# A change to a kernel

A Trainium2 kernel in raw Bass. Each change is traced through the code before it is run; then its result is given, and at the end why.

## The inputs

From the reference program:

~~~python
kernel_name = 'mk_vit_tower_d1_tok_img768_r4_e5d518'
~~~

The reference program's inputs, by name, type and shape:

~~~text
x: float32 [16, 2, 128, 128]
L0_tok_proj_w: float32 [192, 512]
L0_tok_proj_b: float32 [192]
L0_tok_pos_emb: float32 [1, 64, 192]
L0_attn_in_proj_w: float32 [768, 192]
L0_attn_conv_w: float32 [384, 1, 4]
L0_attn_conv_b: float32 [384]
L0_attn_x_proj_w: float32 [80, 384]
L0_attn_dt_proj_w: float32 [384, 48]
L0_attn_dt_proj_b: float32 [384]
L0_attn_A_log: float32 [384, 16]
L0_attn_D: float32 [384]
L0_attn_out_proj_w: float32 [192, 384]
L0_attn_alpha: float32 [384]
L0_attn_feature_gating: float32 [384]
L0_ffn_gate_w: float32 [8, 192]
L0_ffn_w1: float32 [8, 512, 192]
L0_ffn_w2: float32 [8, 192, 512]
L0_ffn_w3: float32 [8, 512, 192]
L0_ffn_ws1: float32 [512, 192]
L0_ffn_ws2: float32 [192, 512]
L0_ffn_ws3: float32 [512, 192]
~~~

## The kernel

This version passes the check below. Parts that the changes do not touch are left out, as marked.

~~~python
import numpy as np
import concourse.bass as bass
import concourse.mybir as mybir
from concourse.alu_op_type import AluOpType as ALU
from contextlib import ExitStack
F32 = mybir.dt.float32
F32R = mybir.dt.float32r
I32 = mybir.dt.int32
U32 = mybir.dt.uint32
ACT = mybir.ActivationFunctionType
AX = mybir.AxisListType
B, C_IN, IMG, PATCH = 16, 2, 128, 16
S = (IMG // PATCH) ** 2
D = 192
DA, DB = 128, D - 128
PD = C_IN * PATCH * PATCH
PK = PD // 128
T = B * S
TT = T // 128
G = 2
GT = T // G
GB = B // G
TPG = TT // G
I = 384
IC = I // 128
N = 16
R = 48
K = 4
NQ = 4
NB = N // NQ
PAIRS = TPG // 2
SLICES = NB * PAIRS
UNIT = 2 * NQ * 128
UNITS = G * IC * SLICES
ROW_B, ROW_C, XP = 64, 96, 112
SLOTS, DBUF = 4, 3
STAGED = 3
POOL_SLICES = 5
E = 8
HID = 512
HC = HID // 128
SLOT_TILES = (2 * T + E * 127) // 128
TILES = TT + SLOT_TILES
ROW = 2 * DA + 4
FIRST_EXPERT, WEIGHT, TOKEN = 2 * DA, 2 * DA + 1, 2 * DA + 3
EPS = 1e-5
PARAMS = K + 1 + 1 + N + 1 + 1 + 1
P_CW, P_CB, P_DTB, P_A, P_D, P_ALPHA, P_FG = 0, K, K + 1, K + 2, K + 2 + N, K + 3 + N, K + 4 + N
def program(nc, xT_d, projT_d, projb_d, pos_d, inT_d, par_d, xpT_d, dtT_d, outT_d, gateT_d, w13T_d, w2T_d, out_d):
    ctx = ExitStack()
    with ctx:
        def sb(name, shape, dt=F32):
            return ctx.enter_context(nc.sbuf_tensor(name, shape, dt))
        def sem(name):
            return ctx.enter_context(nc.semaphore(name))
        c_d = nc.dram_tensor("c_scratch", [G, NB, TPG, NQ, 128], F32).ap()
        rows_d = nc.dram_tensor("rows_scratch", [SLOT_TILES * 128, ROW], F32).ap()
# ... lines 58 to 78 left out
        LATE = 37376
# ... lines 80 to 103 left out
        ysb = place("ysb", [128, 2, D])
# ... lines 105 to 118 left out
        ident = sb("ident", [128, 128])
        ones = sb("ones", [128, 128])
        before = sb("before", [128, 128])
# ... lines 122 to 126 left out
        h0 = sb("h0", [128, TT, D])
        xn = sb("xn", [128, TT, ROW])
# ... lines 129 to 132 left out
        xnT = sb("xnT", [128, 2, T])
# ... lines 134 to 136 left out
        lg = place("lg", [128, TT, E + 2])
        sc = place("sc", [128, TT, E + 2])
        red = place("red", [128, 4, TT])
# ... lines 140 to 150 left out
        posf = place("posf", [128, 2, TT])
        pos_i = place("pos_i", [128, 2, TT], I32)
# ... lines 153 to 169 left out
        ps = ctx.enter_context(nc.psum_tensor("ps", [128, 8, 512], F32))
# ... lines 171 to 179 left out
        low_ok = sem("low_ok")
# ... lines 181 to 188 left out
        rstd_ok = sem("rstd_ok")
        xn_ok = sem("xn_ok")
        ends_ok = sem("ends_ok")
        xn_tr = sem("xn_tr")
        xnT_ok = sem("xnT_ok")
        in_mm = sem("in_mm")
        pads_ok = sem("pads_ok")
# ... lines 196 to 224 left out
        yT_ok = sem("yT_ok")
# ... lines 226 to 233 left out
        lg_ok = sem("lg_ok")
        top_ok = sem("top_ok")
# ... lines 236 to 239 left out
        pos_ok = sem("pos_ok")
# ... lines 241 to 244 left out
        x_high_ok = sem("x_high_ok")
# ... lines 246 to 251 left out
        hT_ok = sem("hT_ok")
        down_mm = sem("down_mm")
        ysb_ok = sem("ysb_ok")
        y_st = [sem(f"y_st{r}") for r in range(2)]
        info_ld = sem("info_ld")
        slots_ok = sem("slots_ok")
        token_ok = sem("token_ok")
# ... lines 259 to 261 left out
        def pair_bank(p):
            return ps[:, 2 * p + 1, 0:2 * D].rearrange("p (q d) -> p q d", q=2)
        def with_output_bank(t):
            return ps[:, FBANK, 0:D] if t < TPG else pair_bank((t - TPG) // 2)[:, t % 2, :]
        ORDER = [(0, 0), (0, 1), (0, 2), (1, 0), (1, 1), (1, 2), (0, 3), (0, 4), (0, 5), (1, 3), (1, 4), (1, 5)]
        PROJ_BANK = [4, 5, 6, 7, 4, 5, 5, 6, 7, 7, 7, 7]
        YBANK, FBANK = 6, 7
# ... lines 269 to 277 left out
        sum_v = out_d.rearrange("(s p) d -> s p d", p=128)
        HALVES = [(0, 0), (0, 1), (8, 0), (1, 0), (2, 0), (2, 1), (3, 0), (3, 1), (4, 1), (1, 1), (4, 0), (5, 0),
                  (5, 1), (6, 0), (6, 1), (7, 0), (7, 1), (8, 1)]
        IN_SCAN, BY_POOL = 2, 5
        ENDS = [v for v in range(len(HALVES)) if HALVES[v][1]]
        def converted_at(s):
            first = CONVERTED + 2 * (s - FIRST_STEP)
            return range(first, min(first + 2, len(HALVES)))
        def low_at(s):
            first = BY_POOL + 1 + 2 * (s - FIRST_STEP)
            return range(first, min(first + 2, len(HALVES)))
        def high_part(act, v):
            e, half = HALVES[v]
            act.wait_ge(raw_ld[v], 16 * (1 + half))
            if half == 0:
                act.activation(w13[:, e, 0, :], w13_raw[e][:, 0, :], ACT.Copy).then_inc(high_ok, 1)
                return
            slot = ENDS.index(v) % STAGED
            if ENDS.index(v) >= STAGED:
                act.wait_ge(low_ok, ENDS[ENDS.index(v) - STAGED] + 1)
            act.activation(ends_high[DB:, slot, :], w13_raw[e][DB:, 1, :], ACT.Copy)
            act.activation(w13[0:DB, e, 2, :], w13_raw[e][0:DB, 1, :], ACT.Copy).then_inc(high_ok, 1)
        def low_part(eng, v):
            e, half = HALVES[v]
            eng.wait_ge(high_ok, v + 1)
            wait(eng, low_ok, v)
            rows, high = (slice(DB, 128), ends_high[DB:, ENDS.index(v) % STAGED, :].bitcast(F32)) if half else (
                slice(0, 128), w13[:, e, 0, :].bitcast(F32))
            eng.tensor_tensor(w13[rows, e, 1 + half, :], w13_raw[e][rows, half, :], high,
                              ALU.subtract).then_inc(low_ok, 1)
        def wait(eng, signal, count):
            if not isinstance(count, int) or count > 0:
                eng.wait_ge(signal, count)
        def early_x(s):
            if s < 2:
                return ps[:, YBANK:FBANK + 1, 128 * s:128 * (s + 1)]
            return xnT[:, :, 128 * s:128 * (s + 1)]
        block = ctx.enter_context(nc.Block())
        FIRST_STEP, CONVERTED = 2, 10
        LOOP_START = TT + 5
        assert (TILES - 2 - LOOP_START) % 2 == 0
        def stage_loop(eng, parts, between):
            def step(s, r, ends):
                for lag, part in parts:
                    if not ends or 0 <= s + lag < TILES:
                        part(s + lag, (r + lag) % 2)
            for s in range(FIRST_STEP, LOOP_START):
                between(s)
                step(s, s % 2, True)
            with eng.Fori(0, (TILES - 2 - LOOP_START) // 2) as j:
                for s in range(LOOP_START, LOOP_START + 2):
                    step(j * 2 + s, s % 2, False)
            for s in range(TILES - 2, TILES + 1):
                step(s, s % 2, True)
        @block.sync
        def _(sp):
# ... lines 334 to 368 left out
            LAST = UNITS - SLICES
# ... lines 370 to 407 left out
            load_half(17)
            sp.wait_ge(cs_ok, UNITS - 2)
            for e in range(5, E + 1):
                load_w2(e)
            def load_rows(n, r):
                wait(sp, xs_tr, n - 1)
                sp.dma_start(xs[:, r, :], rows_v[n][:, 0:2 * DA]).then_inc(xs_ld[r], 16)
            def store_shared(n):
                sp.wait_ge(ysb_ok, n + 1)
                sp.dma_start(sum_v[n], ysb[:, n % 2, :]).then_inc(y_st[n % 2], 16)
            EARLY = TT // 2 + 1
            for n in range(EARLY):
                store_shared(n)
            sp.wait_ge(scat_st, 16 * 2 * TT)
            for n in range(2):
                load_rows(n, n)
            sp.dma_start(info[:, :, :], rows_v[:, :, 2 * DA:].rearrange("s p d -> p s d")).then_inc(info_ld, 16)
            for n in range(EARLY, TT - 1):
                store_shared(n)
            for n in range(2, 4):
                load_rows(n, n % 2)
            store_shared(TT - 1)
            load_rows(4, 0)
            with sp.Fori(0, (SLOT_TILES - 5) // 2) as j:
                for n in range(5, 7):
                    load_rows(j * 2 + n, n % 2)
            sp.wait_ge(sum_st, 16 * SLOT_TILES)
        def inverse_deviation(pool, chain, n):
            pool.wait_ge(aggr_ok, n + 1)
            sl = slice(TPG * (n % G), TPG * (n % G) + TPG)
            if n == G:
                pool.tensor_scalar(negmean[:, :], mv[:, sl, 0], -1.0, None, ALU.mult)
            chain(pool.tensor_scalar(veps[:, sl], mv[:, sl, 1], EPS, 1.0, ALU.add, ALU.mult))
            pool.tensor_tensor(rstd[:, sl], veps[:, sl], neghalf[:, :], ALU.pow).then_inc(rstd_ok, 1)
# ... lines 442 to 455 left out
        def _(pool):
            link = [0]
            def chain(ins):
                link[0] += 1
                ins.then_inc(pool_c, 1)
                pool.wait_ge(pool_c, link[0])
# ... lines 462 to 485 left out
            for n in range(UNITS):
# ... lines 487 to 493 left out
                if n == 42:
                    inverse_deviation(pool, chain, G)
            pool.wait_ge(cs_ok, UNITS)
            for v in range(IN_SCAN, BY_POOL):
                low_part(pool, v)
            pool.wait_ge(low_ok, BY_POOL)
            inverse_deviation(pool, chain, G + 1)
            pool.wait_ge(pos_ok, 1)
            for t in range(TT):
                for k in range(2):
                    pool.indirect_dma_start(
                        out=rows_d, out_offset=bass.IndirectOffsetOnAxis(ap=pos_i[:, k, t:t + 1], axis=0),
                        in_=xn[:, t, :], in_offset=None).then_inc(scat_st, 16)
            def add_result(n, s, r):
                pool.tensor_copy(token_r[:, r:r + 1], token[:, n]).then_inc(token_ok, 1)
                pool.wait_ge(ysb_ok, s + 1)
                wait(pool, sum_st, s * 16 + 16 * -TT)
                pool.wait_ge(token_ok, s + (1 - TT))
                pool.sem_inc(add_start, 1)
                pool.indirect_dma_start(
                    out=out_d, out_offset=bass.IndirectOffsetOnAxis(ap=token_r[:, r:r + 1], axis=0),
                    in_=ysb[:, r, :], in_offset=None, compute_op=ALU.add).then_inc(sum_st, 16)
            pool.wait_ge(slots_ok, 1)
            for r in range(2):
                pool.wait_ge(y_st[r], 16 * TT // 2)
            add_result(slice(0, 1), TT, 0)
            with pool.Fori(0, SLOT_TILES // 2) as j:
                for n in range(1, 3):
                    add_result(bass.ds(j * 2 + n, 1), j * 2 + (n + TT), n % 2)
        def transposed_to_sbuf(act, n):
            g = n % G
            act.wait_ge(xn_tr, n + 1)
            banks, end = ((2, 3), DB) if n < G else ((4 if n > G else YBANK, FBANK), 128)
            act.activation(xnT[:, 0, g * GT:(g + 1) * GT], ps[:, banks[0], :], ACT.Copy).then_inc(xnT_ok, 1)
            if n <= G:
                act.activation(xnT[0:end, 1, g * GT:(g + 1) * GT], ps[0:end, banks[1], :], ACT.Copy).then_inc(xnT_ok, 1)
            if n >= G:
                act.wait_ge(xnT_ok, 2 * (n + 1))
        @block.scalar
        def _(act):
            link = [0]
            def chain(ins):
                link[0] += 1
                ins.then_inc(act_c, 1)
                act.wait_ge(act_c, link[0])
# ... lines 539 to 610 left out
            def y_transposed(z):
                act.wait_ge(nsum_mm, SLICES * (z + 1))
                if z >= 2:
                    act.wait_ge(ysum_mm, z - 1)
                act.activation(yT(z), summed_banks(z), ACT.Copy).then_inc(yT_ok, 1)
# ... lines 616 to 681 left out
            for t in range(TPG):
                last = act.activation(xn[:, t, 0:D], xn[:, t, 0:D], ACT.Copy, scale=rstd[:, t:t + 1]).then_inc(xn_ok, 1)
            act.wait_ge(xn_ok, TPG * (G + 1))
            act.activation(xn[:, 0:TPG, D:2 * DA], xn[:, 0:TPG, DA:D], ACT.Copy).then_inc(ends_ok, 1)
            for v in (3, 4):
                high_part(act, v)
            transposed_to_sbuf(act, G)
            def x_high(s, r):
                wait(act, up_c, s - 1)
                if isinstance(s, int) and s < TT:
                    source = early_x(s)
                else:
                    act.wait_ge(xs_tr, s + (1 - TT))
                    source = ps[:, 4, 0:256].rearrange("p (k n) -> p k n", k=2)
                act.activation(xs_high[:, r, :, :], source, ACT.Copy).then_inc(x_high_ok, 1)
            def silu(s, r):
                act.wait_ge(up_a, s + 1)
                wait(act, hm_ok, s - 1)
                act.activation(sa[:, r, :], ps[:, r, :], ACT.Silu).then_inc(sa_ok, 1)
            def h_copy(s, r):
                act.wait_ge(hm_tr, s + 1)
                act.activation(hT[:, r, :, :], ps[:, 5, :].rearrange("p (c n) -> p c n", c=HC),
                               ACT.Copy).then_inc(hT_ok, 1)
            def between(s):
                for v in converted_at(s):
                    high_part(act, v)
            x_high(0, 0)
            x_high(1, 1)
            act.preload_act_table_set("silu_and_others")
            for v in (5, 6):
                high_part(act, v)
            act.wait_ge(dbu_mm, UNITS)
            y_transposed(G * IC - 1)
            high_part(act, 7)
            silu(0, 0)
            high_part(act, 8)
            x_high(2, 0)
            silu(1, 1)
            high_part(act, 9)
            h_copy(0, 0)
            transposed_to_sbuf(act, G + 1)
            x_high(3, 1)
            act.preload_act_table_set("natural_log_exp_and_others")
            act.wait_ge(lmax_ok, 1)
            act.activation(sc[:, :, :], lg[:, :, :], ACT.Exp).then_inc(lexp_ok, 1)
            silu(2, 0)
            h_copy(1, 1)
            stage_loop(act, [(1, silu), (2, x_high), (0, h_copy)], between)
        @block.vector
        def _(dve):
            link = [0]
            def chain(ins):
                link[0] += 1
                ins.then_inc(dve_c, 1)
                dve.wait_ge(dve_c, link[0])
# ... lines 737 to 755 left out
            def normed(n):
                dve.wait_ge(rstd_ok, n + 1)
                for t in range(TPG * (n % G), TPG * (n % G) + TPG):
                    dve.tensor_scalar(xn[:, t, 0:D], h0[:, t, :], mv[:, t, 0:1], rstd[:, t:t + 1],
                                      ALU.subtract, ALU.mult).then_inc(xn_ok, 1)
                if n >= G:
                    dve.wait_ge(xn_ok, TPG * (n + 1))
                    tiles = slice(TPG * (n % G), TPG * (n % G) + TPG)
                    dve.tensor_copy(xn[:, tiles, D:2 * DA], xn[:, tiles, DA:D]).then_inc(ends_ok, 1)
            dve.memset(hp[:, :, :, :, 0:K - 1].rearrange("p g i b s -> p (g i b) s"), 0.0).then_inc(pads_ok, 1)
            dve.wait_ge(ld_pos, 48)
            chain(dve.tensor_tensor(posb[:, :], posb[:, :], projb[:, :], ALU.add))
# ... lines 768 to 828 left out
            def gated_sum(z):
                g, i = z // IC, z % IC
                dve.wait_ge(ysum_mm, z + 1)
                dve.wait_ge(gate_ok, g + 1)
                dve.tensor_tensor(sg[:, g, i, :], ps[:, YBANK, :], sg[:, g, i, :], ALU.mult).then_inc(y_ok, 1)
# ... lines 834 to 859 left out
            def second_rows():
                for p in range(2):
                    pair_with_output(p)
                for t in range(TPG, TT):
                    dve.wait_ge(h1_ok, TPG + (t - TPG) // 2 + 1)
                    last = dve.bn_stats(stats[:, t, :], h0[:, t, :])
                chain(last)
                for t in range(TPG, TT):
                    last = dve.bn_aggr(mv[:, t, :], stats[:, t, :])
                last.then_inc(aggr_ok, 1)
            def read_logits(g):
                dve.wait_ge(lg_mm, g + 1)
                tiles = slice(TPG * g, TPG * (g + 1))
                dve.tensor_copy(lg[:, tiles, 0:E], ps[:, 4, 0:TPG * E].rearrange("p (t e) -> p t e", t=TPG)
                                ).then_inc(lg_ok, 1)
            def largest(g):
                dve.wait_ge(lg_ok, g + 1)
                for t in range(TPG * g, TPG * (g + 1)):
                    last = dve.max(m8[:, t, :], lg[:, t, 0:E])
                last.then_inc(top_ok, 1)
            def largest_at(g):
                dve.wait_ge(top_ok, g + 1)
                for t in range(TPG * g, TPG * (g + 1)):
                    last = dve.max_index(ix[:, t, :], m8[:, t, :], lg[:, t, 0:E])
                chain(last)
            def shifted_logits():
                chain(dve.tensor_copy(lg[:, :, E:E + 2], m8[:, :, 0:2]))
                dve.tensor_tensor(lg[:, :, :], lg[:, :, :], m8[:, :, 0:1].to_broadcast([128, TT, E + 2]),
                                  ALU.subtract).then_inc(lmax_ok, 1)
            def one_hots():
                chain(dve.tensor_copy(ixf[:, :, :], ix[:, :, 0:2].rearrange("p t k -> p k t")))
                chain(dve.tensor_tensor(
                    hot[:, :, :, :].rearrange("p k t e -> p (k t) e"),
                    iota[:, 0:E].unsqueeze(1).to_broadcast([128, 2 * TT, E]),
                    ixf[:, :, :].rearrange("p k t -> p (k t)").unsqueeze(2).to_broadcast([128, 2 * TT, E]),
                    ALU.is_equal))
                chain(dve.tensor_tensor(msum[:, :, 1:].rearrange("p e t -> p t e"), hot[:, 0, :, :], hot[:, 1, :, :],
                                        ALU.add))
                dve.tensor_tensor_scan(mcum[:, :, :].rearrange("p e t -> p (e t)"),
                                       same_expert[:, :, :].rearrange("p e t -> p (e t)"),
                                       msum[:, :, :].rearrange("p e t -> p (e t)"), 0.0,
                                       ALU.mult, ALU.add).then_inc(mcum_ok, 1)
            def token_weights():
                dve.wait_ge(lexp_ok, 1)
                chain(dve.tensor_reduce(red[:, 1, :], sc[:, :, 0:E], AX.X, ALU.add))
                chain(dve.reciprocal(red[:, 1, :], red[:, 1, :]))
                chain(dve.tensor_tensor(sc[:, :, E:E + 2], sc[:, :, E:E + 2],
                                        red[:, 1, :].unsqueeze(2).to_broadcast([128, TT, 2]), ALU.mult))
                chain(dve.tensor_tensor(red[:, 2, :], sc[:, :, E], sc[:, :, E + 1], ALU.add))
                chain(dve.tensor_scalar(red[:, 2, :], red[:, 2, :], 1e-20, None, ALU.add))
                chain(dve.reciprocal(red[:, 2, :], red[:, 2, :]))
                dve.wait_ge(ids_ok, 1)
                dve.tensor_copy(xn[:, :, FIRST_EXPERT], ixf[:, 0, :])
                chain(dve.tensor_tensor(xn[:, :, WEIGHT:WEIGHT + 2], sc[:, :, E:E + 2],
                                        red[:, 2, :].unsqueeze(2).to_broadcast([128, TT, 2]), ALU.mult))
            def tile_counts():
                dve.wait_ge(rank_mm, 1)
                ranks = ps[:, 4, 0:E * (TT + 1)].rearrange("p (e t) -> p e t", e=E)
                dve.tensor_copy(rank[:, :, :], ranks[:, :, 0:TT].rearrange("p e t -> p t e"))
                chain(dve.tensor_copy(cnt[:, :], ranks[:, :, TT]))
                gt_v = gt[:, :].rearrange("p (e k) -> p e k", k=TT)
                chain(dve.tensor_tensor(gt_v, cnt[:, :].unsqueeze(2).to_broadcast([128, E, TT]),
                                        steps[:, :].unsqueeze(1).to_broadcast([128, E, TT]), ALU.is_gt))
                chain(dve.tensor_reduce(ntile[:, :], gt_v, AX.X, ALU.add))
                chain(dve.tensor_tensor_scan(tend[:, :], ones[:, 0:E], ntile[:, :], 0.0, ALU.mult, ALU.add))
                chain(dve.tensor_tensor(base[:, :], tend[:, :], ntile[:, :], ALU.subtract))
            def slots():
                chain(dve.tensor_scalar(base[:, :], base[:, :], 128.0, None, ALU.mult))
                chain(dve.tensor_tensor(rank[:, :, :], rank[:, :, :],
                                        base[:, :].unsqueeze(1).to_broadcast([128, TT, E]), ALU.add))
                for k in range(2):
                    last = dve.tensor_tensor(hot[:, k, :, :], hot[:, k, :, :], rank[:, :, :], ALU.mult)
                chain(last)
                chain(dve.tensor_reduce(posf[:, :, :], hot[:, :, :, :], AX.X, ALU.add))
                dve.tensor_copy(pos_i[:, :, :], posf[:, :, :]).then_inc(pos_ok, 1)
            def tile_experts():
                chain(dve.tensor_tensor(tcmp[:, :, :], iota[:, :].unsqueeze(2).to_broadcast([128, SLOT_TILES, E]),
                                        tend[:, :].unsqueeze(1).to_broadcast([128, SLOT_TILES, E]), ALU.is_ge))
                chain(dve.tensor_reduce(tef[:, :], tcmp[:, :, :], AX.X, ALU.add))
                chain(dve.tensor_scalar(tef[:, :], tef[:, :], float(E - 1), None, ALU.min))
                dve.tensor_copy(te[:, :], tef[:, :]).then_inc(te_ok, 1)
            def slot_weights():
                dve.wait_ge(info_ld, 16)
                dve.tensor_copy(token[:, :], info[:, :, TOKEN - 2 * DA])
                for k, same in enumerate((ALU.is_equal, ALU.not_equal)):
                    last = dve.tensor_tensor(chosen[:, k, :], info[:, :, FIRST_EXPERT - 2 * DA], tef[:, :], same)
                chain(last)
                for k in range(2):
                    last = dve.tensor_tensor(chosen[:, k, :], chosen[:, k, :], info[:, :, WEIGHT + k - 2 * DA],
                                             ALU.mult)
                chain(last)
                dve.tensor_tensor(weight[:, :], chosen[:, 0, :], chosen[:, 1, :], ALU.add).then_inc(slots_ok, 1)
                dve.wait_ge(slots_ok, 1)
                for r in range(2):
                    dve.wait_ge(y_st[r], 16 * TT // 2)
            def x_low(s, r):
                dve.wait_ge(x_high_ok, s + 1)
                if isinstance(s, int) and s < TT:
                    source = early_x(s)
                else:
                    source = ps[:, 4, 0:256].rearrange("p (k n) -> p k n", k=2)
                dve.tensor_tensor(xs_low[:, r, :, :], source, xs_high[:, r, :, :].bitcast(F32),
                                  ALU.subtract).then_inc(x_low_ok, 1)
            def gated(s, r):
                dve.wait_ge(up_c, s + 1)
                dve.wait_ge(sa_ok, s + 1)
                dve.tensor_tensor(hm[:, r, :], ps[:, 2 + r, :], sa[:, r, :], ALU.mult).then_inc(hm_ok, 1)
            def result(s, r):
                dve.wait_ge(down_mm, s + 1)
                if isinstance(s, int) and s < TT:
                    wait(dve, y_st[r], 16 * (s // 2))
                    dve.tensor_tensor(ysb[:, r, :], ps[:, 6 + r, 0:D], h0[:, s, :], ALU.add).then_inc(ysb_ok, 1)
                    return
                if not isinstance(s, int) or s >= TT + 2:
                    dve.wait_ge(sum_st, s * 16 + -16 * (TT + 1))
                n = slice(s - TT, s - TT + 1) if isinstance(s, int) else bass.ds(s + -TT, 1)
                dve.tensor_tensor(ysb[:, r, :], ps[:, 6 + r, 0:D], weight[:, n].to_broadcast([128, D]),
                                  ALU.mult).then_inc(ysb_ok, 1)
            def between(s):
                if s == FIRST_STEP + 1:
                    tile_experts()
                if s == TT + 1:
                    slot_weights()
                for v in low_at(s):
                    low_part(dve, v)
            read_logits(0)
            dve.wait_ge(cs_ok, UNITS - 1)
            dve.wait_ge(x_high_ok, 2)
            x_low(0, 0)
            x_low(1, 1)
            largest(0)
            largest_at(0)
            gated_sum(G * IC - 1)
            second_rows()
            gated(0, 0)
            x_low(2, 0)
            normed(G + 1)
            dve.wait_ge(xn_tr, G + 2)
            dve.tensor_copy(xnT[:, 1, GT:T], ps[:, FBANK, :]).then_inc(xnT_ok, 1)
            gated(1, 1)
            low_part(dve, BY_POOL)
            read_logits(1)
            largest(1)
            dve.wait_ge(top_ok, G)
            largest_at(1)
            shifted_logits()
            one_hots()
            token_weights()
            tile_counts()
            slots()
            x_low(3, 1)
            result(0, 0)
            gated(2, 0)
            stage_loop(dve, [(1, gated), (2, x_low), (-1, result)], between)
        @block.tensor
        def _(pe):
            def transposes(n):
                g = n % G
                if n < G:
                    banks, end = (2, 3), DB
                else:
                    banks, end = (4 if n > G else YBANK, FBANK), 128
                if n == 1:
                    pe.wait_ge(xnT_ok, 2)
                if n == G:
                    pe.wait_ge(y_ok, G * IC - 1)
                if n == G + 1:
                    pe.wait_ge(lg_ok, 1)
                for q in range(TPG):
                    pe.wait_ge(xn_ok, TPG * n + q + 1)
                    pe.transpose(ps[:, banks[0], 128 * q:128 * (q + 1)], xn[:, TPG * g + q, 0:DA], ident[:, :])
                if n >= G:
                    pe.wait_ge(ends_ok, n - G + 1)
                for q in range(TPG):
                    last = pe.transpose(ps[0:end, banks[1], 128 * q:128 * (q + 1)], xn[:, TPG * g + q, DA:DA + end],
                                        ident[:, :])
                last.then_inc(xn_tr, 1)
            pe.wait_ge(ld_proj, 16)
            for t in range(TT):
# ... lines 1039 to 1049 left out
            PROJ_FREE = {4: 1, 5: 2, 6: 6, 7: 3, 8: 4, 10: 10, 11: 11}
# ... lines 1051 to 1136 left out
            def summed(n):
                z, s = n // SLICES, n % SLICES
                pe.wait_ge(cs_ok, n + 1)
                if s == 0:
                    if z >= 2:
                        pe.wait_ge(yT_ok, z - 1)
                    else:
                        pe.wait_ge(uT_ok, 1) if z == 0 else pe.wait_ge(hidden_ok, 2 * IC + 1)
                for q in range(2):
                    t = 2 * (s % PAIRS) + q
                    for c in range(NQ):
                        at_state = (q * NQ + c) * 128
                        last = pe.matmul(summed_banks(z)[:, 128 * t:128 * (t + 1)],
                                         states[:, n % SLOTS, at_state:at_state + 128], ident[:, :],
                                         start=(s == 0 and q == 0 and c == 0), stop=True, is_transpose=True,
                                         skip_group_check=True)
                last.then_inc(nsum_mm, 1)
            def skip(z):
                g, i = z // IC, z % IC
                if z:
                    pe.wait_ge(y_ok, z)
                else:
                    pe.wait_ge(hidden_ok, 2 * IC + 2)
                if z == G * IC - 1:
                    pe.wait_ge(x_low_ok, 2)
                pe.matmul(ps[:, YBANK, :], diagD[:, i, :], hid[g][:, i, :], start=True, stop=True)
            def sum_after_skip(z):
                pe.wait_ge(yT_ok, z + 1)
                for q in range(TPG):
                    last = pe.matmul(ps[:, YBANK, 128 * q:128 * (q + 1)], yT(z)[:, 128 * q:128 * (q + 1)], ident[:, :],
                                     start=False, stop=True, is_transpose=True, skip_group_check=True)
                last.then_inc(ysum_mm, 1)
# ... lines 1169 to 1178 left out
            def pair_output(p, chunks):
                pe.wait_ge(y_ok, IC + chunks[-1] + 1)
                pe.wait_ge(scan_ok, UNITS - 1 + p)
                for q in range(2):
                    t = 2 * p + q
                    for i in chunks:
                        last = pe.matmul(with_output_bank(TPG + t), sg[:, 1, i, 128 * t:128 * (t + 1)], outT[:, i, :],
                                         start=(q == 0 and i == 0), stop=True, skip_group_check=True)
                if chunks[-1] == IC - 1:
                    last.then_inc(op_mm, 1)
            LAG = SLOTS - 1
# ... lines 1190 to 1210 left out
                    skip(n // SLICES - 1)
                    sum_after_skip(n // SLICES - 1)
            def logits(g):
                pe.wait_ge(xnT_ok, 2 * (G + g + 1))
                for t in range(TPG * g, TPG * (g + 1)):
                    o = ps[:, 4, (t - TPG * g) * E:(t - TPG * g + 1) * E]
                    pe.matmul(o, xnT[:, 0, 128 * t:128 * (t + 1)], gateTa[:, :], start=True, stop=False)
                    last = pe.matmul(o, xnT[0:DB, 1, 128 * t:128 * (t + 1)], gateTb[:, :], start=False, stop=True)
                last.then_inc(lg_mm, 1)
# ... lines 1220 to 1226 left out
            def expert(weights, s):
                if isinstance(s, int) and s < TT:
                    return weights[:, 0]
                n = slice(s - TT, s - TT + 1) if isinstance(s, int) else bass.ds(s + -TT, 1)
                return weights[:, 1:E + 1][:, pe.value_load(te[0:1, n], min_val=0, max_val=E - 1)]
# ... lines 1232 to 1241 left out
            def up_first(s, r, we):
                pe.wait_ge(x_low_ok, s + 1)
                wait(pe, hm_ok, s - 1)
                up_half(s, r, we, 0).then_inc(up_a, 1)
            def up_second(s, r, we):
                up_half(s, r, we, 1).then_inc(up_c, 1)
            def up(s, r):
                we = expert(w13, s)
                up_first(s, r, we)
                up_second(s, r, we)
            def h_transposes(s, r):
                pe.wait_ge(hm_ok, s + 1)
                wait(pe, hT_ok, s)
                for c in range(HC):
                    last = pe.transpose(ps[:, 5, 128 * c:128 * (c + 1)], hm[:, r, 128 * c:128 * (c + 1)], ident[:, :])
                last.then_inc(hm_tr, 1)
            def down(s, r):
                we = expert(w2, s)
                pe.wait_ge(hT_ok, s + 1)
                if isinstance(s, int) and s == 1:
                    pe.wait_ge(xnT_ok, 2 * (G + 2))
                wait(pe, ysb_ok, s - 1)
                for c in range(HC):
                    last = pe.matmul(ps[:, 6 + r, 0:D], hT[:, r, c, :], we[:, c * D:(c + 1) * D],
                                     start=(c == 0), stop=(c == HC - 1))
                last.then_inc(down_mm, 1)
            def ranks():
                pe.wait_ge(mcum_ok, 1)
                pe.wait_ge(consts_ok, 3)
                o = ps[:, 4, 0:E * (TT + 1)]
                pe.matmul(o, ones[:, :], mcum[:, :, :].rearrange("p e t -> p (e t)"), start=True, stop=True)
                pe.matmul(o.rearrange("p (e t) -> p e t", e=E)[:, :, 0:TT], before[:, :], msum[:, :, 1:],
                          start=False, stop=True, skip_group_check=True).then_inc(rank_mm, 1)
            def between(s):
                if s == TT - 1:
                    pe.wait_ge(te_ok, 1)
                    pe.wait_ge(ld_w2, 16 * E)
                    pe.wait_ge(low_ok, len(HALVES))
            shared = w13[:, 0]
            transposes(G)
            summed(UNITS - 3)
            logits(0)
            pair_output(0, range(IC - 1))
            summed(UNITS - 2)
            pair_output(1, range(IC - 1))
            skip(G * IC - 1)
            summed(UNITS - 1)
            sum_after_skip(G * IC - 1)
            pe.wait_ge(ld_w2s, 16)
            pe.wait_ge(low_ok, IN_SCAN)
            up_first(0, 0, shared)
            for p in range(2):
                pair_output(p, range(IC - 1, IC))
            up_second(0, 0, shared)
            pe.wait_ge(h1_ok, TPG + 2)
            up(1, 1)
            h_transposes(0, 0)
            transposes(G + 1)
            down(0, 0)
            logits(1)
            up_first(2, 0, shared)
            h_transposes(1, 1)
            ranks()
            up_second(2, 0, shared)
            stage_loop(pe, [(1, up), (2, x_transposes), (0, h_transposes), (-1, down)], between)
_ARRAYS = ("xT", "projT", "projb", "pos", "inT", "params", "xpT", "dtT", "outT", "gateT", "w13T", "w2T")
def kernel(x, L0_tok_proj_w, L0_tok_proj_b, L0_tok_pos_emb, L0_attn_in_proj_w, L0_attn_conv_w, L0_attn_conv_b,
           L0_attn_x_proj_w, L0_attn_dt_proj_w, L0_attn_dt_proj_b, L0_attn_A_log, L0_attn_D, L0_attn_out_proj_w,
           L0_attn_alpha, L0_attn_feature_gating, L0_ffn_gate_w, L0_ffn_w1, L0_ffn_w2, L0_ffn_w3,
           L0_ffn_ws1, L0_ffn_ws2, L0_ffn_ws3):
    import concourse.bacc as bacc
    from concourse.bass_utils import run_bass_kernel_spmd
    a = np.asarray
    col = lambda v: a(v).reshape(I, 1)
    side = IMG // PATCH
    w1 = np.concatenate([a(L0_ffn_ws1)[None], a(L0_ffn_w1)]).transpose(0, 2, 1)
    w3 = np.concatenate([a(L0_ffn_ws3)[None], a(L0_ffn_w3)]).transpose(0, 2, 1)
    xp = a(L0_attn_x_proj_w)
    laid = {
        "xT": (a(x).reshape(B, C_IN, side, PATCH, side, PATCH).transpose(0, 1, 2, 4, 3, 5)
               .reshape(T, PD).T),
        "projT": a(L0_tok_proj_w).T,
        "projb": a(L0_tok_proj_b),
        "pos": a(L0_tok_pos_emb)[0],
        "inT": a(L0_attn_in_proj_w).T,
        "params": np.concatenate([a(L0_attn_conv_w)[:, 0], col(L0_attn_conv_b), col(L0_attn_dt_proj_b),
                                  a(L0_attn_A_log), col(L0_attn_D), col(L0_attn_alpha),
                                  col(L0_attn_feature_gating)], axis=1),
        "xpT": np.concatenate([xp[0:R], np.zeros((ROW_B - R, I)), xp[R:R + N], np.zeros((ROW_C - ROW_B - N, I)),
                               xp[R + N:]]).astype(np.float32).T,
        "dtT": a(L0_attn_dt_proj_w).T,
        "outT": a(L0_attn_out_proj_w).T,
        "gateT": a(L0_ffn_gate_w).T,
        "w13T": np.concatenate([w1, w3], axis=2),
        "w2T": np.concatenate([a(L0_ffn_ws2)[None], a(L0_ffn_w2)]).transpose(0, 2, 1),
    }
    laid = {n: np.ascontiguousarray(v) for n, v in laid.items()}
    nc = bacc.Bacc("TRN2", target_bir_lowering=False, num_devices=1)
    args = [nc.dram_tensor("in_" + n, laid[n].shape, F32, kind="ExternalInput").ap() for n in _ARRAYS]
    out = nc.dram_tensor("out", (T + 128, D), F32, kind="ExternalOutput").ap()
    program(nc, *args, out)
    r = run_bass_kernel_spmd(nc, [{"in_" + n: v for n, v in laid.items()}], core_ids=[0])
    return r.results[0]["out"][0:T].reshape(B, S, D)
~~~

## The check

Each version is built for the chip and then run in the instruction-level simulator with its race detector on. The run must end, and the outputs must be finite and agree with the reference within bounds. A version can fail by a data race, a semaphore race, a deadlock, NaN or inf, wrong values, a read of memory that it has not written, or a refusal by the build. The simulator fills memory that was never written with NaN and refuses most reads of bytes that still belong to an earlier tile. The race detector takes semaphore waits and drains, with what follows from them, as order. Queue order serves between TensorE's matmuls and transposes, except in the row-tile case below; on another engine it does not order a compute instruction's write after an earlier compute instruction's read, whatever the distance. It also counts as data races, when nothing orders them, two engines on one PSUM bank and 32-partition quadrant, reads included; two matmuls from different row tiles of one tiling mode into one bank and quadrant; and two Pool instructions in which different Q7 cores both read or both write the same 16 partitions, the cores being counted from each operand's start partition. A wait on an engine's compute instruction covers its earlier compute instructions. Most reads of SBUF or PSUM bytes last written under another tensor's name are refused, padding included.

## Change 1, to the kernel above

~~~diff
--- before.py
+++ after.py
@@ -189,6 +189,7 @@
         rstd_ok = sem("rstd_ok")
         xn_ok = sem("xn_ok")
         ends_ok = sem("ends_ok")
+        tail_x = [sem(f"tail_x{p}") for p in range(2)]
         xn_tr = sem("xn_tr")
         xnT_ok = sem("xnT_ok")
         in_mm = sem("in_mm")
@@ -284,7 +285,7 @@
             first = CONVERTED + 2 * (s - FIRST_STEP)
             return range(first, min(first + 2, len(HALVES)))
         def low_at(s):
-            first = BY_POOL + 1 + 2 * (s - FIRST_STEP)
+            first = BY_POOL + 2 + 2 * (s - FIRST_STEP)
             return range(first, min(first + 2, len(HALVES)))
         def high_part(act, v):
             e, half = HALVES[v]
@@ -308,12 +309,17 @@
         def wait(eng, signal, count):
             if not isinstance(count, int) or count > 0:
                 eng.wait_ge(signal, count)
+        def pair_x_bank(p):
+            return FBANK if p else 4
+        def pair_x(p):
+            return (xnT[:, :, GT + 256 * p:GT + 256 * (p + 1)],
+                    ps[:, pair_x_bank(p), :].rearrange("p (k n) -> p k n", k=2))
         def early_x(s):
             if s < 2:
                 return ps[:, YBANK:FBANK + 1, 128 * s:128 * (s + 1)]
             return xnT[:, :, 128 * s:128 * (s + 1)]
         block = ctx.enter_context(nc.Block())
-        FIRST_STEP, CONVERTED = 2, 10
+        FIRST_STEP, CONVERTED = 1, 10
         LOOP_START = TT + 5
         assert (TILES - 2 - LOOP_START) % 2 == 0
         def stage_loop(eng, parts, between):
@@ -415,18 +421,16 @@
             def store_shared(n):
                 sp.wait_ge(ysb_ok, n + 1)
                 sp.dma_start(sum_v[n], ysb[:, n % 2, :]).then_inc(y_st[n % 2], 16)
-            EARLY = TT // 2 + 1
+            EARLY = TT - 2
             for n in range(EARLY):
                 store_shared(n)
             sp.wait_ge(scat_st, 16 * 2 * TT)
             for n in range(2):
                 load_rows(n, n)
             sp.dma_start(info[:, :, :], rows_v[:, :, 2 * DA:].rearrange("s p d -> p s d")).then_inc(info_ld, 16)
-            for n in range(EARLY, TT - 1):
+            for n in range(EARLY, TT):
                 store_shared(n)
-            for n in range(2, 4):
-                load_rows(n, n % 2)
-            store_shared(TT - 1)
+                load_rows(n - EARLY + 2, n % 2)
             load_rows(4, 0)
             with sp.Fori(0, (SLOT_TILES - 5) // 2) as j:
                 for n in range(5, 7):
@@ -498,6 +502,9 @@
                 low_part(pool, v)
             pool.wait_ge(low_ok, BY_POOL)
             inverse_deviation(pool, chain, G + 1)
+            pool.wait_ge(xn_ok, TPG * (G + 2))
+            low_part(pool, BY_POOL + 1)
+            pool.wait_ge(low_ok, BY_POOL + 2)
             pool.wait_ge(pos_ok, 1)
             for t in range(TT):
                 for k in range(2):
@@ -523,10 +530,9 @@
         def transposed_to_sbuf(act, n):
             g = n % G
             act.wait_ge(xn_tr, n + 1)
-            banks, end = ((2, 3), DB) if n < G else ((4 if n > G else YBANK, FBANK), 128)
+            banks, end = ((2, 3), DB) if n < G else ((YBANK, FBANK), 128)
             act.activation(xnT[:, 0, g * GT:(g + 1) * GT], ps[:, banks[0], :], ACT.Copy).then_inc(xnT_ok, 1)
-            if n <= G:
-                act.activation(xnT[0:end, 1, g * GT:(g + 1) * GT], ps[0:end, banks[1], :], ACT.Copy).then_inc(xnT_ok, 1)
+            act.activation(xnT[0:end, 1, g * GT:(g + 1) * GT], ps[0:end, banks[1], :], ACT.Copy).then_inc(xnT_ok, 1)
             if n >= G:
                 act.wait_ge(xnT_ok, 2 * (n + 1))
         @block.scalar
@@ -685,7 +691,8 @@
             act.activation(xn[:, 0:TPG, D:2 * DA], xn[:, 0:TPG, DA:D], ACT.Copy).then_inc(ends_ok, 1)
             for v in (3, 4):
                 high_part(act, v)
-            transposed_to_sbuf(act, G)
+            act.preload_act_table_set("silu_and_others")
+            high_part(act, 5)
             def x_high(s, r):
                 wait(act, up_c, s - 1)
                 if isinstance(s, int) and s < TT:
@@ -705,27 +712,27 @@
             def between(s):
                 for v in converted_at(s):
                     high_part(act, v)
+            act.wait_ge(xn_tr, G + 1)
             x_high(0, 0)
             x_high(1, 1)
-            act.preload_act_table_set("silu_and_others")
-            for v in (5, 6):
-                high_part(act, v)
+            transposed_to_sbuf(act, G)
+            high_part(act, 6)
             act.wait_ge(dbu_mm, UNITS)
             y_transposed(G * IC - 1)
-            high_part(act, 7)
+            for v in (7, 8):
+                high_part(act, v)
             silu(0, 0)
-            high_part(act, 8)
-            x_high(2, 0)
-            silu(1, 1)
+            act.wait_ge(xn_tr, G + 2)
+            out, x = pair_x(0)
+            act.activation(out, x, ACT.Copy).then_inc(tail_x[0], 1)
             high_part(act, 9)
-            h_copy(0, 0)
-            transposed_to_sbuf(act, G + 1)
-            x_high(3, 1)
             act.preload_act_table_set("natural_log_exp_and_others")
             act.wait_ge(lmax_ok, 1)
             act.activation(sc[:, :, :], lg[:, :, :], ACT.Exp).then_inc(lexp_ok, 1)
-            silu(2, 0)
-            h_copy(1, 1)
+            x_high(2, 0)
+            silu(1, 1)
+            act.wait_ge(tail_x[1], 1)
+            h_copy(0, 0)
             stage_loop(act, [(1, silu), (2, x_high), (0, h_copy)], between)
         @block.vector
         def _(dve):
@@ -758,10 +765,6 @@
                 for t in range(TPG * (n % G), TPG * (n % G) + TPG):
                     dve.tensor_scalar(xn[:, t, 0:D], h0[:, t, :], mv[:, t, 0:1], rstd[:, t:t + 1],
                                       ALU.subtract, ALU.mult).then_inc(xn_ok, 1)
-                if n >= G:
-                    dve.wait_ge(xn_ok, TPG * (n + 1))
-                    tiles = slice(TPG * (n % G), TPG * (n % G) + TPG)
-                    dve.tensor_copy(xn[:, tiles, D:2 * DA], xn[:, tiles, DA:D]).then_inc(ends_ok, 1)
             dve.memset(hp[:, :, :, :, 0:K - 1].rearrange("p g i b s -> p (g i b) s"), 0.0).then_inc(pads_ok, 1)
             dve.wait_ge(ld_pos, 48)
             chain(dve.tensor_tensor(posb[:, :], posb[:, :], projb[:, :], ALU.add))
@@ -870,7 +873,7 @@
             def read_logits(g):
                 dve.wait_ge(lg_mm, g + 1)
                 tiles = slice(TPG * g, TPG * (g + 1))
-                dve.tensor_copy(lg[:, tiles, 0:E], ps[:, 4, 0:TPG * E].rearrange("p (t e) -> p t e", t=TPG)
+                dve.tensor_copy(lg[:, tiles, 0:E], ps[:, 5 - g, 0:TPG * E].rearrange("p (t e) -> p t e", t=TPG)
                                 ).then_inc(lg_ok, 1)
             def largest(g):
                 dve.wait_ge(lg_ok, g + 1)
@@ -902,16 +905,13 @@
             def token_weights():
                 dve.wait_ge(lexp_ok, 1)
                 chain(dve.tensor_reduce(red[:, 1, :], sc[:, :, 0:E], AX.X, ALU.add))
-                chain(dve.reciprocal(red[:, 1, :], red[:, 1, :]))
-                chain(dve.tensor_tensor(sc[:, :, E:E + 2], sc[:, :, E:E + 2],
-                                        red[:, 1, :].unsqueeze(2).to_broadcast([128, TT, 2]), ALU.mult))
-                chain(dve.tensor_tensor(red[:, 2, :], sc[:, :, E], sc[:, :, E + 1], ALU.add))
-                chain(dve.tensor_scalar(red[:, 2, :], red[:, 2, :], 1e-20, None, ALU.add))
+                chain(dve.scalar_tensor_tensor(red[:, 2, :], red[:, 1, :], 1e-20, sc[:, :, E], ALU.mult, ALU.add))
+                chain(dve.tensor_tensor(red[:, 2, :], red[:, 2, :], sc[:, :, E + 1], ALU.add))
                 chain(dve.reciprocal(red[:, 2, :], red[:, 2, :]))
                 dve.wait_ge(ids_ok, 1)
                 dve.tensor_copy(xn[:, :, FIRST_EXPERT], ixf[:, 0, :])
-                chain(dve.tensor_tensor(xn[:, :, WEIGHT:WEIGHT + 2], sc[:, :, E:E + 2],
-                                        red[:, 2, :].unsqueeze(2).to_broadcast([128, TT, 2]), ALU.mult))
+                dve.tensor_tensor(xn[:, :, WEIGHT:WEIGHT + 2], sc[:, :, E:E + 2],
+                                  red[:, 2, :].unsqueeze(2).to_broadcast([128, TT, 2]), ALU.mult).then_inc(pos_ok, 1)
             def tile_counts():
                 dve.wait_ge(rank_mm, 1)
                 ranks = ps[:, 4, 0:E * (TT + 1)].rearrange("p (e t) -> p e t", e=E)
@@ -931,7 +931,7 @@
                     last = dve.tensor_tensor(hot[:, k, :, :], hot[:, k, :, :], rank[:, :, :], ALU.mult)
                 chain(last)
                 chain(dve.tensor_reduce(posf[:, :, :], hot[:, :, :, :], AX.X, ALU.add))
-                dve.tensor_copy(pos_i[:, :, :], posf[:, :, :]).then_inc(pos_ok, 1)
+                chain(dve.tensor_copy(pos_i[:, :, :], posf[:, :, :]))
             def tile_experts():
                 chain(dve.tensor_tensor(tcmp[:, :, :], iota[:, :].unsqueeze(2).to_broadcast([128, SLOT_TILES, E]),
                                         tend[:, :].unsqueeze(1).to_broadcast([128, SLOT_TILES, E]), ALU.is_ge))
@@ -976,63 +976,66 @@
                 dve.tensor_tensor(ysb[:, r, :], ps[:, 6 + r, 0:D], weight[:, n].to_broadcast([128, D]),
                                   ALU.mult).then_inc(ysb_ok, 1)
             def between(s):
-                if s == FIRST_STEP + 1:
+                if s == 2:
                     tile_experts()
                 if s == TT + 1:
                     slot_weights()
                 for v in low_at(s):
                     low_part(dve, v)
-            read_logits(0)
             dve.wait_ge(cs_ok, UNITS - 1)
-            dve.wait_ge(x_high_ok, 2)
+            dve.wait_ge(xnT_ok, 2 * (G + 1))
             x_low(0, 0)
             x_low(1, 1)
+            gated_sum(G * IC - 1)
+            second_rows()
+            low_part(dve, BY_POOL)
+            normed(G + 1)
+            dve.wait_ge(xn_tr, G + 3)
+            out, x = pair_x(1)
+            dve.tensor_copy(out, x).then_inc(tail_x[1], 1)
+            read_logits(0)
             largest(0)
             largest_at(0)
-            gated_sum(G * IC - 1)
-            second_rows()
-            gated(0, 0)
-            x_low(2, 0)
-            normed(G + 1)
-            dve.wait_ge(xn_tr, G + 2)
-            dve.tensor_copy(xnT[:, 1, GT:T], ps[:, FBANK, :]).then_inc(xnT_ok, 1)
-            gated(1, 1)
-            low_part(dve, BY_POOL)
             read_logits(1)
             largest(1)
-            dve.wait_ge(top_ok, G)
             largest_at(1)
             shifted_logits()
             one_hots()
-            token_weights()
+            gated(0, 0)
             tile_counts()
             slots()
-            x_low(3, 1)
-            result(0, 0)
-            gated(2, 0)
+            token_weights()
+            x_low(2, 0)
+            gated(1, 1)
             stage_loop(dve, [(1, gated), (2, x_low), (-1, result)], between)
         @block.tensor
         def _(pe):
             def transposes(n):
                 g = n % G
-                if n < G:
-                    banks, end = (2, 3), DB
-                else:
-                    banks, end = (4 if n > G else YBANK, FBANK), 128
+                banks, end = ((2, 3), DB) if n < G else ((YBANK, FBANK), 128)
                 if n == 1:
                     pe.wait_ge(xnT_ok, 2)
                 if n == G:
                     pe.wait_ge(y_ok, G * IC - 1)
-                if n == G + 1:
-                    pe.wait_ge(lg_ok, 1)
                 for q in range(TPG):
                     pe.wait_ge(xn_ok, TPG * n + q + 1)
                     pe.transpose(ps[:, banks[0], 128 * q:128 * (q + 1)], xn[:, TPG * g + q, 0:DA], ident[:, :])
                 if n >= G:
-                    pe.wait_ge(ends_ok, n - G + 1)
+                    pe.wait_ge(ends_ok, 1)
                 for q in range(TPG):
-                    last = pe.transpose(ps[0:end, banks[1], 128 * q:128 * (q + 1)], xn[:, TPG * g + q, DA:DA + end],
-                                        ident[:, :])
+                    last = pe.transpose(ps[0:end, banks[1], 128 * q:128 * (q + 1)],
+                                        xn[:, TPG * g + q, DA:DA + end], ident[:, :])
+                last.then_inc(xn_tr, 1)
+            def last_transposes(p):
+                out = ps[:, pair_x_bank(p), :].rearrange("p (k q n) -> p k q n", k=2, q=2)
+                for q in range(2):
+                    t = TPG + 2 * p + q
+                    pe.wait_ge(xn_ok, G * TPG + t + 1)
+                    pe.transpose(out[:, 0, q, :], xn[:, t, 0:DA], ident[:, :])
+                pe.wait_ge(ends_ok, p + 2)
+                for q in range(2):
+                    t = TPG + 2 * p + q
+                    last = pe.transpose(out[:, 1, q, :], xn[:, t, DA:2 * DA], ident[:, :])
                 last.then_inc(xn_tr, 1)
             pe.wait_ge(ld_proj, 16)
             for t in range(TT):
@@ -1211,9 +1214,13 @@
                     skip(n // SLICES - 1)
                     sum_after_skip(n // SLICES - 1)
             def logits(g):
-                pe.wait_ge(xnT_ok, 2 * (G + g + 1))
+                if g == 0:
+                    pe.wait_ge(xnT_ok, 2 * (G + 1))
+                    pe.wait_ge(yT_ok, G * IC)
                 for t in range(TPG * g, TPG * (g + 1)):
-                    o = ps[:, 4, (t - TPG * g) * E:(t - TPG * g + 1) * E]
+                    if g and t % 2 == 0:
+                        pe.wait_ge(tail_x[(t - TPG) // 2], 1)
+                    o = ps[:, 5 - g, (t - TPG * g) * E:(t - TPG * g + 1) * E]
                     pe.matmul(o, xnT[:, 0, 128 * t:128 * (t + 1)], gateTa[:, :], start=True, stop=False)
                     last = pe.matmul(o, xnT[0:DB, 1, 128 * t:128 * (t + 1)], gateTb[:, :], start=False, stop=True)
                 last.then_inc(lg_mm, 1)
@@ -1258,8 +1265,6 @@
             def down(s, r):
                 we = expert(w2, s)
                 pe.wait_ge(hT_ok, s + 1)
-                if isinstance(s, int) and s == 1:
-                    pe.wait_ge(xnT_ok, 2 * (G + 2))
                 wait(pe, ysb_ok, s - 1)
                 for c in range(HC):
                     last = pe.matmul(ps[:, 6 + r, 0:D], hT[:, r, c, :], we[:, c * D:(c + 1) * D],
@@ -1280,29 +1285,28 @@
             shared = w13[:, 0]
             transposes(G)
             summed(UNITS - 3)
-            logits(0)
+            summed(UNITS - 2)
             pair_output(0, range(IC - 1))
-            summed(UNITS - 2)
+            summed(UNITS - 1)
+            skip(G * IC - 1)
+            sum_after_skip(G * IC - 1)
             pair_output(1, range(IC - 1))
-            skip(G * IC - 1)
-            summed(UNITS - 1)
-            sum_after_skip(G * IC - 1)
+            for p in range(2):
+                pair_output(p, range(IC - 1, IC))
             pe.wait_ge(ld_w2s, 16)
             pe.wait_ge(low_ok, IN_SCAN)
             up_first(0, 0, shared)
+            logits(0)
             for p in range(2):
-                pair_output(p, range(IC - 1, IC))
+                last_transposes(p)
+            logits(1)
             up_second(0, 0, shared)
             pe.wait_ge(h1_ok, TPG + 2)
-            up(1, 1)
+            up_first(1, 1, shared)
+            ranks()
+            up_second(1, 1, shared)
+            pe.wait_ge(lg_ok, 1)
             h_transposes(0, 0)
-            transposes(G + 1)
-            down(0, 0)
-            logits(1)
-            up_first(2, 0, shared)
-            h_transposes(1, 1)
-            ranks()
-            up_second(2, 0, shared)
             stage_loop(pe, [(1, up), (2, x_transposes), (0, h_transposes), (-1, down)], between)
 _ARRAYS = ("xT", "projT", "projb", "pos", "inT", "params", "xpT", "dtT", "outT", "gateT", "w13T", "w2T")
 def kernel(x, L0_tok_proj_w, L0_tok_proj_b, L0_tok_pos_emb, L0_attn_in_proj_w, L0_attn_conv_w, L0_attn_conv_b,
~~~

### Trace

1. The diff, hunk by hunk.
   - New semaphores `tail_x[0..1]`.
   - `low_at` starts at BY_POOL + 2, and FIRST_STEP goes from 2 to 1.
   - `pair_x_bank` and `pair_x`: bank 4 for pair 0, bank 7 for pair 1, and xnT columns GT + 256p.
   - SP: EARLY becomes TT - 2, and the shared stores interleave with the row loads.
   - Pool: adds a wait on xn_ok and `low_part(pool, 6)`.
   - ACT: `transposed_to_sbuf` always copies both banks; the prologue is reordered; ACT copies pair 0 of the tail.
   - DVE: `normed` loses its copy into `xn[:, tiles, D:2 * DA]` and the `ends_ok` increment. `read_logits` uses bank 5 - g. `token_weights` is shortened. `pos_ok` moves to `token_weights`. The prologue is reordered, and DVE copies pair 1.
   - PE: `transposes` handles only n <= G; `last_transposes(p)` is new; `logits` waits on yT_ok, xnT_ok and tail_x; `down` loses a wait; the prologue is reordered.

2. Constants. T = 1024, TT = 8, G = 2, TPG = 4, PAIRS = 2, GT = 512, IC = 3, NB = 4, SLICES = 8, UNITS = 48. SLOT_TILES = (2048 + 1016) // 128 = 23, so TILES = 31. LOOP_START = 13 and (31 - 2 - 13) = 16 is even.

3. Step coverage. With FIRST_STEP = 1, step 1 runs silu(2), x_high(3), h_copy(1) on ACT; gated(2), x_low(3), result(0) on DVE; up(2), x_transposes(3), h_transposes(1), down(0) on PE. The prologues do items 0 and 1 of the gate, 0 to 2 of x_high and x_low, and item 0 of h_copy. No item is missed. x_transposes(3) is unprinted; early tiles presumably need nothing there, and nothing is built on that.

4. The weight halves. high_part runs for v = 3, 4, 5, 6, 7, 8, 9 and then 10, 11 at s = 1, in order. low_part runs on Pool for 2, 3, 4, on DVE for 5, on Pool for 6, and on DVE for 7, 8 at s = 1. `wait(eng, low_ok, v)` keeps these in order. ENDS is 1, 5, 7, 8, 9, and so on. high_part(8) has index 3 and waits for low_ok 2. high_part(9) has index 4 and waits for low_ok 6, which DVE's `low_part(dve, BY_POOL)` supplies before `normed(G + 1)`. The only input that step needs is high_ok 6, from ACT's high_part(5). No cycle arises here.

5. Banks 6 and 7 after `transposes(G)`. Can ACT's reads and DVE's x_low overlap on one bank? ACT waits for xn_tr 3, does x_high(0), x_high(1), then both copies. DVE now waits `dve.wait_ge(xnT_ok, 2 * (G + 1))`, which is 6, reached when both ACT copies are done. x_low then reads alone. `skip(5)` on PE waits for x_low_ok 2 before it writes bank 6. That closes with the line `pe.wait_ge(x_low_ok, 2)`.

6. Bank 5 for logits(0). Its earlier readers include the yT copy; `pe.wait_ge(yT_ok, G * IC)` covers the last of them if summed_banks(5) lies there. `summed_banks` is not printed, so nothing more is claimed. h_transposes(0) writes bank 5 only after `pe.wait_ge(lg_ok, 1)`, so the DVE read comes first.

7. Who supplies `ends_ok`? The new PE code says `pe.wait_ge(ends_ok, p + 2)`: p = 0 needs 2 and p = 1 needs 3. The increments need counting.
   - On ACT, `act.activation(xn[:, 0:TPG, D:2 * DA], ...).then_inc(ends_ok, 1)` gives one.
   - In the kernel before the change, `normed(3)` gave the second with `dve.tensor_copy(xn[:, tiles, D:2 * DA], xn[:, tiles, DA:D]).then_inc(ends_ok, 1)`. The diff deletes exactly these lines.
   - The added lines hold no `then_inc(ends_ok, ...)`. Pool's addition is `pool.wait_ge(xn_ok, TPG * (G + 2))` followed by low_part, which increments low_ok only. ACT's addition increments tail_x[0]. DVE's additions increment tail_x[1] and pos_ok.

   The printed total is therefore 1, against waits for 2 and 3.

8. Could an unseen line raise it? The left-out parts are unchanged by the diff, and `gate_ends` is among the unprinted names. The old PE code waited for `ends_ok` n - G + 1, so 1 and then 2. An unseen extra increment would have let those waits pass without their copies, in a version that passes the race detector. Two unseen increments would be needed here. The printed lines give no ground for them.

9. Following the stall. PE reaches `last_transposes(0)` once `up_first(0, 0)` and `logits(0)` are issued. Their needs are met: x_low_ok 1, low_ok 2, xnT_ok 6, yT_ok 6. For tiles 4 and 5 it waits for xn_ok 8 + 4 + 1 = 13 and 14. DVE's normed(3) raises xn_ok to 16 after rstd_ok 4, which Pool supplies. PE issues the two transposes of columns 0 to 127 into bank 4, then waits for ends_ok >= 2 with the value at 1.

10. What the others do meanwhile. ACT does silu(0), since up_a 1 has arrived, then waits for xn_tr 4 (`G + 2`). xn_tr stands at 3, because the increment sits on the last transpose behind the PE wait. DVE finishes normed(3) and waits for xn_tr 5. Pool finishes low_part(6), whose high_ok 7 came from ACT, and waits for pos_ok 1, behind DVE. SP waits for ysb_ok 1. No waiting engine holds an increment of ends_ok ahead of it; ACT's single one is long past. The stop is permanent.

11. Without that wait the half-columns would matter as well. `xn[:, t, DA:2 * DA]` covers columns 128 to 255, and for tiles 4 to 7 no printed line now writes columns 192 to 255. The wait stops the run before that read.

12. Remaining places, briefly.
   - `token_weights`: (e1/S)/((e1 + e2)/S + 1e-20) equals e1/(e1 + e2 + 1e-20·S), which the new form computes.
   - `scalar_tensor_tensor` has SBUF operands of 128 partitions with an immediate scalar, which is sound.
   - `pos_ok` on the last token_weights write comes after chained slots. The FIRST_EXPERT copy precedes it on the same engine, and a wait on an engine's compute instruction covers its earlier compute instructions.
   - SP: y_st[r] still reaches 64 from four stores of each parity, and the loads cover rows 0 to 4 before the loop.
   - Bank 7 for pair 1: ACT's copy of it is behind xnT_ok 6, which logits(0) waited for.

13. Weighing. No race was found among the accesses before the stall. The missing `ends_ok` increments stop PE on every schedule, and ACT, DVE, Pool and SP then wait behind it. The forecast is a deadlock at `pe.wait_ge(ends_ok, p + 2)` with p = 0. The remaining doubt is an unprinted increment of that semaphore.

Verdict before the run: it deadlocks (chance of passing: 4 in 100).

### Result

The version deadlocked.

~~~text
DeadlockException: Deadlock detected!
simulate(): machine quiescent with 51 timeline(s) still parked — deadlock:
  core 0 I-1562: parked on SemWait { wait: SyncWait { sync_type: semaphore, id: 144, ant_name: Some("xn_tr"), wait_mode: sem_ge_imm, wait_value: Some(5), wait_reg: None }, receive_overhead_ns: 7 }
  core 0 I-197: parked on SemWait { wait: SyncWait { sync_type: semaphore, id: 211, ant_name: Some("ysb_ok"), wait_mode: sem_ge_imm, wait_value: Some(1), wait_reg: None }, receive_overhead_ns: 0 }
  core 0 I-2763: parked on SemWait { wait: SyncWait { sync_type: semaphore, id: 141, ant_name: Some("ends_ok"), wait_mode: sem_ge_imm, wait_value: Some(2), wait_reg: None }, receive_overhead_ns: 29 }
[cut]
~~~

## Trying a fix

Step 7 found it: I-2763 is parked on ends_ok for 2, the wait of last_transposes(0); I-1562 (xn_tr 5) and I-197 (ysb_ok 1) follow behind. The message is cut. Pool's new xn_ok wait is where both missing column copies fit.

~~~diff
--- before.py
+++ after.py
@@ -504,4 +504,7 @@
             inverse_deviation(pool, chain, G + 1)
             pool.wait_ge(xn_ok, TPG * (G + 2))
+            for p in range(2):
+                tiles = slice(TPG + 2 * p, TPG + 2 * p + 2)
+                pool.tensor_copy(xn[:, tiles, D:2 * DA], xn[:, tiles, DA:D]).then_inc(ends_ok, 1)
             low_part(pool, BY_POOL + 1)
             pool.wait_ge(low_ok, BY_POOL + 2)
~~~

ACT's increment plus two on Pool gives 3, and each pair's columns 192 to 255 are written before its transposes. The copies follow xn_ok 16, which follows PE's wait for ends_ok 1 through xn_tr and xnT_ok. The scatter reads xn after pos_ok, ordered behind the copies through PE and DVE. The chief risk is a later fault that the stall hid, in the reordered bank use or in left-out lines; the printed waits seem to cover it. Chance of passing: 85 in 100.

The patched version deadlocked.

~~~text
DeadlockException: Deadlock detected!
simulate(): machine quiescent with 8 timeline(s) still parked — deadlock:
  Core 0: PE waits for SP, SP waits for DVE, DVE waits for ACT, ACT waits for PE.
  The program has branches, so an instruction said to be still to come may never run.
  Core 0: PE is stuck at I-2957 (EventSemaphore, just before kernel.py:1235): xs_ld0 (Sem199) is 0 and must be >= 16. SP I-209 (DMACopy, kernel.py:420) would add 16, but comes 1 instruction after I-207, where SP is stuck; 3 more instructions would add to it.
  Core 0: SP is stuck at I-207 (DMACopy, kernel.py:423): ysb_ok (Sem211) is 5 and must be >= 6. DVE I-1729 (TensorTensor, kernel.py:974) would add 1, but comes 2 instructions after I-1726, where DVE is stuck; 11 more instructions would add to it.
[cut]
~~~

### A second try, on top of the first

The first fault is gone: PE is past ends_ok and deep in its loop, where a second fault of the change shows. PE waits for xs_ld0 16, so for SP's load_rows(0, 0). SP stands before it at ysb_ok 6 with 5, which is store_shared(5): the change raised EARLY from TT // 2 + 1 = 5 to TT - 2 = 6. But ysb_ok 6 comes from result(5) in step 6, after down(5), and PE issues x_transposes(8) before down(5) in that step; it likely holds the xs_ld0 wait. DVE's x_low(8) waits for ACT's x_high(8), and that for xs_tr 1 from PE. The message is cut. Rows 0 and 1 must be loaded after at most five stores; result(4) belongs to step 5. Store 5 then follows the info load, and the interleaved pairs stay.

~~~diff
--- before.py
+++ after.py
@@ -422,5 +422,5 @@
                 sp.wait_ge(ysb_ok, n + 1)
                 sp.dma_start(sum_v[n], ysb[:, n % 2, :]).then_inc(y_st[n % 2], 16)
-            EARLY = TT - 2
+            EARLY = TT - 3
             for n in range(EARLY):
                 store_shared(n)
@@ -429,7 +429,8 @@
                 load_rows(n, n)
             sp.dma_start(info[:, :, :], rows_v[:, :, 2 * DA:].rearrange("s p d -> p s d")).then_inc(info_ld, 16)
-            for n in range(EARLY, TT):
+            store_shared(EARLY)
+            for n in range(EARLY + 1, TT):
                 store_shared(n)
-                load_rows(n - EARLY + 2, n % 2)
+                load_rows(n - EARLY + 1, n % 2)
             load_rows(4, 0)
             with sp.Fori(0, (SLOT_TILES - 5) // 2) as j:
~~~

Stores 0 to 4 need results of step 5 at most, so rows 0 and 1 arrive for x_transposes(8) and (9). Then come store 5, store 6, row 2, store 7, row 3 and row 4: slots 0, 1, 0 as before, each y_st at 64. Store 6 needs step 7 and row 2 serves step 8; store 7 needs step 8 and row 3 serves step 9. The remaining risk is a race or wrong value in parts the run never reached. Chance of passing: 88 in 100.

The patched version passed the check.

The run confirms both repairs together; the patched version was not run on a chip. It cures both faults: the copies write the missing columns, and EARLY = 5 breaks the circle between row loads and stores. Given up is the sixth store ahead of the loads. The copy of pair 0 waits until all four tiles are normalised. `normed(G + 1)` could hold the copies. The second try's remark on `x_transposes(8)` is an inference about left-out lines. Its limit of five stores is needed for row 0 only: row 1 serves step 7 and could also follow store 5, whose result comes in step 6.

## Why change 1 failed

The first deciding rule comes from the code: a wait above the sum of all increments never ends. Before the change, the copy in `normed` gave the second increment that the old wait in `transposes` needed.

The second rule concerns program order on two queues. A load that TensorE waits for must not stand on SP behind a store whose data depend on TensorE work issued after that wait. The old `EARLY = TT // 2 + 1` kept the first two row loads behind results of earlier steps.

A chip would hang too (not run); the Trainium skill's "Debugging Trainium Hangs" lists an unsatisfiable semaphore wait as a cause.

The trace in hindsight. Step 7 decided the first deadlock, and steps 9 and 10 followed it to the parked waits. Step 12 hid the second one: its SP item counted stores and row loads but did not check their order against TensorE's steps, and step 3 left `x_transposes` open.

Step 4 has a false part: "The only input that step needs is high_ok 6". `low_part(dve, BY_POOL)` also waits for `low_ok` 5, which Pool's part 4 completes, so no cycle follows.

The first result settles the doubt in steps 8 and 13 about an unseen increment. Step 6 rested on the unprinted `summed_banks`.

To carry over. When a change removes an increment of a semaphore or raises a wait on it, add up the remaining increments and compare the sum with the largest wait; where a producer block is removed, check who now writes the bytes that it wrote. When it moves stores ahead of loads on one queue, check in which step each store's result is made and in which step each load is needed.
